# A change to a kernel

A Trainium2 kernel in raw Bass. Each change is traced through the code before it is run; then its result is given, and at the end why.

## The inputs

The reference program's inputs, by name, type and shape:

~~~text
dense_ctx: float32 [512, 16]
ids: int32 [512, 39]
tbl_0: float32 [125000, 16]
tbl_1: float32 [1000, 16]
tbl_2: float32 [1250, 16]
tbl_3: float32 [12500, 16]
tbl_4: float32 [1250, 16]
tbl_5: float32 [1000, 16]
tbl_6: float32 [125000, 16]
tbl_7: float32 [1250, 16]
tbl_8: float32 [1000, 16]
tbl_9: float32 [1000, 16]
tbl_10: float32 [1000, 16]
tbl_11: float32 [12500, 16]
tbl_12: float32 [125000, 16]
tbl_13: float32 [12500, 16]
tbl_14: float32 [1250, 16]
tbl_15: float32 [125000, 16]
tbl_16: float32 [12500, 16]
tbl_17: float32 [1250, 16]
tbl_18: float32 [1250, 16]
tbl_19: float32 [125000, 16]
tbl_20: float32 [1250, 16]
tbl_21: float32 [1250, 16]
tbl_22: float32 [12500, 16]
tbl_23: float32 [1000, 16]
tbl_24: float32 [12500, 16]
tbl_25: float32 [125000, 16]
tbl_26: float32 [1250, 16]
tbl_27: float32 [125000, 16]
tbl_28: float32 [12500, 16]
tbl_29: float32 [125000, 16]
tbl_30: float32 [125000, 16]
tbl_31: float32 [1250, 16]
tbl_32: float32 [1000, 16]
tbl_33: float32 [125000, 16]
tbl_34: float32 [1000, 16]
tbl_35: float32 [125000, 16]
tbl_36: float32 [12500, 16]
tbl_37: float32 [1250, 16]
tbl_38: float32 [12500, 16]
W_top1: float32 [272, 512]
b_top1: float32 [512]
W_top2: float32 [512, 256]
b_top2: float32 [256]
W_top3: float32 [256, 1]
L0_rec_W0: float32 [1521, 128]
L0_rec_W1: float32 [4992, 128]
~~~

## The kernel

This version passes the check below.

~~~python
from contextlib import ExitStack
import concourse.bass as bass
import concourse.mybir as mybir
import numpy as np
F = 39
D = 16
B = 512
O = 128
P = 128
TILES = B // P
SHIFTS = (F + 1) // 2
PER = 3
R = PER * F
PT = -(-SHIFTS // PER)
ROWS = [min(PER, SHIFTS - PER * t) * F for t in range(PT)]
CH = 512
CB = CH // D
CPT = P // CB
CHUNKS = TILES * CPT
SUBS = CH // P
SB = P // D
GW = F + 1
UPC = -(-PT // 2)
UNITS = CHUNKS * UPC
UPT = CPT * UPC
LAG = 2
GOFF = UPC + LAG + 1
GROUPS = [(0, 13), (13, 26), (26, F)]
SPLIT_AT = [4, 9, 12]
X_AT = UPT - 2
S2_STEPS = 12
HID1, HID2, DC = 512, 256, 16
H1T, H2T = HID1 // P, HID2 // P
XJ = 2
PREP = XJ + 2 * CPT
def unit_tiles(p):
    return [t for t in (2 * p, 2 * p + 1) if t < PT]
def build(nc, ids, tables, dense_t, w0_pair, w0_mirror, w1, wt1, bt1, wt2, bt2, wt3, select, ident16, ident32, out):
    f32, bf16, f32r, i32 = mybir.dt.float32, mybir.dt.bfloat16, mybir.dt.float32r, mybir.dt.int32
    ACT, ALU = mybir.ActivationFunctionType, mybir.AluOpType
    ctx = ExitStack()
    with ctx:
        def sb(name, shape, dt=f32):
            return ctx.enter_context(nc.sbuf_tensor(name, shape, dt))
        def bank(name):
            return ctx.enter_context(nc.psum_tensor(name, [P, 512], f32))
        def sem(name):
            return ctx.enter_context(nc.semaphore(name))
        ids_sb = sb("ids_sb", [P, TILES, F], i32)
        emb = sb("emb", [P, TILES, F * D])
        parts = sb("parts", [P, 3, F * D], bf16)
        xs = sb("xs", [R, 2, P, D], bf16)
        xa = sb("xa", [R, 2, P, D])
        sel = sb("sel", [R, PT + 1, R], bf16)
        id16 = sb("id16", [P, P], bf16)
        id32 = sb("id32", [P, P])
        z = sb("z", [R, 2, 2, CH])
        z_hi = sb("z_hi", [R, 3, 2, CH], f32r)
        z_lo = sb("z_lo", [R, 3, 2, CH], f32r)
        w0p = sb("w0p", [R, PT, O])
        w0m = sb("w0m", [R, PT, O])
        w0_hi = sb("w0_hi", [R, PT, O], f32r)
        w0_lo = sb("w0_lo", [R, PT, O], f32r)
        xi = sb("xi", [O, CH])
        xit_hi = sb("xit_hi", [P, 2, CH], f32r)
        xit_lo = sb("xit_lo", [P, 2, CH], f32r)
        xt = sb("xt", [P, 2, 2, SUBS, GW], f32r)
        diag = sb("diag", [P, 2, 2, SUBS, SB, GW], f32r)
        g = sb("g", [O, 2, GW, P])
        w1_sb = sb("w1_sb", [O, F, O])
        z1 = sb("z1", [O, B])
        z2 = sb("z2", [O, B])
        dt_sb = sb("dt_sb", [DC, B])
        wt1_sb = sb("wt1_sb", [P, 2, HID1])
        wt1c_sb = sb("wt1c_sb", [DC, HID1])
        wt2_sb = sb("wt2_sb", [P, H1T, HID2])
        wt3_sb = sb("wt3_sb", [P, H2T])
        bt1_sb = sb("bt1_sb", [P, H1T])
        bt2_sb = sb("bt2_sb", [P, H2T])
        hidden = g[:, 0, :, :].rearrange("p m b -> p (m b)")
        h1 = hidden[:, 0:H1T * B].rearrange("p (k b) -> p k b", b=B)
        h2 = hidden[:, H1T * B:(H1T + H2T) * B].rearrange("p (k b) -> p k b", b=B)
        y_sb = sb("y_sb", [1, B])
        b_bank = [bank(f"b_bank{j}") for j in range(3)]
        l1_bank = bank("l1_bank")
        xit_bank = bank("xit_bank")
        prep_bank = bank("prep_bank")
        g_bank = bank("g_bank")
        s2_bank = bank("s2_bank")
        prep16 = prep_bank[:, :].bitcast(bf16)
        ids_in = sem("ids_in")
        consts_in = sem("consts_in")
        w0_in = sem("w0_in")
        w1_in = sem("w1_in")
        mlp_in = sem("mlp_in")
        gathered = [[sem(f"gathered{bt}_{k}") for k in range(len(GROUPS))] for bt in range(TILES)]
        hi_cast = sem("hi_cast")
        rest1 = sem("rest1")
        mid_cast = sem("mid_cast")
        lo_cast = sem("lo_cast")
        prep_filled = sem("prep_filled")
        prep_taken = sem("prep_taken")
        xt_hi_done = sem("xt_hi_done")
        w0_summed = sem("w0_summed")
        w0_split = sem("w0_split")
        zeroed = sem("zeroed")
        selected = sem("selected")
        product = sem("product")
        rounded = sem("rounded")
        remainder = sem("remainder")
        l1_used = sem("l1_used")
        xi_copied = sem("xi_copied")
        xi_turned = sem("xi_turned")
        xit_hi_done = sem("xit_hi_done")
        xit_lo_done = sem("xit_lo_done")
        diag_in = [sem(f"diag_in{j}") for j in range(2)]
        g_summed = sem("g_summed")
        g_copied = sem("g_copied")
        s2_done = sem("s2_done")
        z_copied = sem("z_copied")
        mlp_mm = sem("mlp_mm")
        mlp_act = sem("mlp_act")
        y_copied = sem("y_copied")
        y_out = sem("y_out")
        block = ctx.enter_context(nc.Block())
        def x_job(bt, k):
            return PREP * bt + k
        def a_job(bt, c):
            return PREP * bt + XJ + 2 * c
        def xt_job(bt, c):
            return PREP * bt + XJ + 1 + 2 * c
        def q_of(u, j=0):
            return u // UPC * PT + 2 * (u % UPC) + j
        GATE = [0, 3 * P, B]
        MLP_MM = H1T + H2T + 1
        @block.gpsimd
        def _(pool):
            pool.wait_ge(ids_in, 16)
            for bt in range(TILES):
                for k, (lo, hi) in enumerate(GROUPS):
                    for f in range(lo, hi):
                        nc.gpsimd.indirect_dma_start(
                            emb[:, bt, f * D:(f + 1) * D], None, tables[f],
                            bass.IndirectOffsetOnAxis(ids_sb[:, bt, f:f + 1], 0)).then_inc(gathered[bt][k], 16)
        @block.sync
        def _(sp):
            sp.dma_start(ids_sb[:], ids).then_inc(ids_in, 16)
            sp.dma_start(w0p[:], w0_pair.rearrange("t p o -> p t o")).then_inc(w0_in, 16)
            sp.dma_start(w0m[:], w0_mirror.rearrange("t p o -> p t o")).then_inc(w0_in, 16)
            sp.dma_start(sel[:], select).then_inc(consts_in, 16)
            sp.dma_start(id16[:], ident16).then_inc(consts_in, 16)
            sp.dma_start(id32[:], ident32).then_inc(consts_in, 16)
            sp.dma_start(w1_sb[:], w1.rearrange("(m n) o -> n m o", n=O)).then_inc(w1_in, 16)
            sp.dma_start(wt1_sb[:], wt1[0:2 * P, :].rearrange("(k p) h -> p k h", p=P)).then_inc(mlp_in, 16)
            sp.dma_start(wt1c_sb[:], wt1[2 * P:2 * P + DC, :]).then_inc(mlp_in, 16)
            sp.dma_start(wt2_sb[:], wt2.rearrange("(k p) h -> p k h", p=P)).then_inc(mlp_in, 16)
            sp.dma_start(wt3_sb[:], wt3).then_inc(mlp_in, 16)
            sp.dma_start(bt1_sb[:], bt1).then_inc(mlp_in, 16)
            sp.dma_start(bt2_sb[:], bt2).then_inc(mlp_in, 16)
            sp.dma_start(dt_sb[:], dense_t).then_inc(mlp_in, 16)
            sp.wait_ge(zeroed, 3)
            for i in range(CHUNKS):
                sp.wait_ge(prep_taken, xt_job(i // CPT, i % CPT) + 1)
                if i >= 2:
                    sp.wait_ge(g_summed, SUBS * (i - 1))
                for b in range(SB):
                    sp.dma_start(diag[b * D:(b + 1) * D, i % 2, :, :, b, :].bitcast(f32),
                                 xt[b * D:(b + 1) * D, i % 2, :, :, :].bitcast(f32)).then_inc(diag_in[i % 2], 16)
            sp.wait_ge(y_copied, 2)
            sp.dma_start(out.rearrange("b o -> o b"), y_sb[:]).then_inc(y_out, 16)
            sp.wait_ge(y_out, 16)
        @block.scalar
        def _(act):
            def cast_hi(bt, k):
                lo, hi = (x * D for x in GROUPS[k])
                act.wait_ge(gathered[bt][k], 16 * (GROUPS[k][1] - GROUPS[k][0]))
                if bt:
                    act.wait_ge(prep_filled, x_job(bt - 1, XJ - 1) + 1)
                nc.scalar.activation(parts[:, 0, lo:hi], emb[:, bt, lo:hi], ACT.Copy).then_inc(hi_cast, 1)
            def cast_mid(bt, k):
                lo, hi = (x * D for x in GROUPS[k])
                act.wait_ge(rest1, len(GROUPS) * bt + k + 1)
                nc.scalar.activation(parts[:, 1, lo:hi], emb[:, bt, lo:hi], ACT.Copy).then_inc(mid_cast, 1)
            def take_x(bt, k):
                act.wait_ge(prep_filled, x_job(bt, k) + 1)
                nc.scalar.activation(
                    xs[:, bt % 2, :, k * D // XJ:(k + 1) * D // XJ],
                    prep16[0:R, :].rearrange("p (d b) -> p b d", b=P),
                    ACT.Copy).then_inc(prep_taken, 1)
            def take_a(bt, c):
                act.wait_ge(prep_filled, a_job(bt, c) + 1)
                nc.scalar.activation(xa[:, bt % 2, c * CB:(c + 1) * CB, :],
                                     prep_bank[0:R, :].rearrange("p (b d) -> p b d", d=D),
                                     ACT.Copy).then_inc(prep_taken, 1)
            def take_xt(bt, c):
                i = bt * CPT + c
                act.wait_ge(prep_filled, xt_job(bt, c) + 1)
                if i >= 2:
                    act.wait_ge(diag_in[i % 2], 16 * SB * (i // 2))
                nc.scalar.activation(xt[:, i % 2, 0, :, 0:F],
                                     prep_bank[:, 0:SUBS * GW].rearrange("p (s m) -> p s m", m=GW)[:, :, 0:F],
                                     ACT.Copy).then_inc(xt_hi_done, 1)
            for k in range(len(GROUPS)):
                cast_hi(0, k)
                cast_mid(0, k)
            for k in range(XJ):
                take_x(0, k)
            take_a(0, 0)
            for s in range(UNITS + GOFF):
                bt, v = divmod(s, UPT)
                if s < UNITS:
                    n = len(unit_tiles(s % UPC))
                    rows = ROWS[unit_tiles(s % UPC)[0]]
                    act.wait_ge(product, q_of(s, n))
                    if s >= 3:
                        act.wait_ge(l1_used, s - 2)
                    nc.scalar.activation(z_hi[0:rows, s % 3, 0:n, :], z[0:rows, s % 2, 0:n, :],
                                         ACT.Copy).then_inc(rounded, 1)
                j = s - GOFF
                if j >= 0:
                    gt = j // (CPT * SUBS)
                    act.wait_ge(g_summed, j + 1)
                    if gt >= 2 and j % (CPT * SUBS) == 0:
                        act.wait_ge(s2_done, gt - 1)
                        act.wait_ge(z_copied, 2 * (gt - 1))
                    b0 = j % (CPT * SUBS) * SB
                    nc.scalar.activation(g[:, gt % 2, :, b0:b0 + SB],
                                         g_bank[:, 0:SB * GW].rearrange("p (b m) -> p m b", m=GW),
                                         ACT.Copy).then_inc(g_copied, 1)
                if s >= UPC + LAG - 1 and (s - UPC - LAG + 1) % UPC == 0 and (s - UPC - LAG + 1) // UPC < CHUNKS:
                    i = (s - UPC - LAG + 1) // UPC
                    act.wait_ge(l1_used, UPC * (i + 1))
                    if i:
                        act.wait_ge(xi_turned, i)
                    nc.scalar.activation(xi[:], l1_bank[:], ACT.Copy).then_inc(xi_copied, 1)
                if s >= UPC + LAG and (s - UPC - LAG) % UPC == 0 and (s - UPC - LAG) // UPC < CHUNKS:
                    i = (s - UPC - LAG) // UPC
                    act.wait_ge(xi_turned, i + 1)
                    if i >= 2:
                        act.wait_ge(g_summed, SUBS * (i - 1))
                    nc.scalar.activation(xit_hi[:, i % 2, :], xit_bank[:], ACT.Copy).then_inc(xit_hi_done, 1)
                if bt < TILES:
                    if v % UPC == 1:
                        take_xt(bt, v // UPC)
                    if v % UPC == 2 and v // UPC < CPT - 1:
                        take_a(bt, v // UPC + 1)
                if bt + 1 < TILES:
                    for k, at in enumerate(SPLIT_AT):
                        if v == at:
                            cast_hi(bt + 1, k)
                        if v == at + 1:
                            cast_mid(bt + 1, k)
                    if v in (X_AT, X_AT + 1):
                        take_x(bt + 1, v - X_AT)
                    if v == X_AT + 1:
                        take_a(bt + 1, 0)
                if s == UNITS + GOFF - 1:
                    act.wait_ge(mlp_in, 16 * 7)
            def relus(m, w, first, n, bias):
                lo, hi = GATE[m:m + 2]
                for k in range(n):
                    act.wait_ge(mlp_mm, MLP_MM * m + first + k + 1)
                    nc.scalar.activation(w[:, k, lo:hi], b_bank[(first + k) % 3][:, 0:hi - lo], ACT.Relu,
                                         bias=bias[:, k:k + 1]).then_inc(mlp_act, 1)
            for m in range(2):
                relus(m, h1, 0, H1T, bt1_sb)
                relus(m, h2, H1T, H2T, bt2_sb)
        @block.vector
        def _(dve):
            def rest_hi(bt, k):
                lo, hi = (x * D for x in GROUPS[k])
                dve.wait_ge(hi_cast, len(GROUPS) * bt + k + 1)
                nc.vector.tensor_sub(emb[:, bt, lo:hi], emb[:, bt, lo:hi], parts[:, 0, lo:hi]).then_inc(rest1, 1)
            def rest_mid(bt, k):
                lo, hi = (x * D for x in GROUPS[k])
                dve.wait_ge(mid_cast, len(GROUPS) * bt + k + 1)
                if bt:
                    dve.wait_ge(prep_filled, x_job(bt - 1, XJ - 1) + 1)
                nc.vector.tensor_sub(parts[:, 2, lo:hi], emb[:, bt, lo:hi], parts[:, 1, lo:hi]).then_inc(lo_cast, 1)
            nc.vector.memset(diag[:].bitcast(f32), 0.0).then_inc(zeroed, 1)
            nc.vector.memset(xt[:, :, 0, :, F:GW].bitcast(f32), 1.0).then_inc(zeroed, 1)
            nc.vector.memset(xt[:, :, 1, :, F:GW].bitcast(f32), 0.0).then_inc(zeroed, 1)
            dve.wait_ge(w0_in, 32)
            nc.vector.tensor_add(w0p[:], w0p[:], w0m[:]).then_inc(w0_summed, 1)
            dve.wait_ge(w0_summed, 1)
            nc.vector.tensor_copy(w0_hi[:], w0p[:]).then_inc(w0_summed, 1)
            dve.wait_ge(w0_summed, 2)
            nc.vector.tensor_sub(w0_lo[:], w0p[:], w0_hi[:].bitcast(f32)).then_inc(w0_split, 1)
            for k in range(len(GROUPS)):
                rest_hi(0, k)
                rest_mid(0, k)
            def low(u):
                n = len(unit_tiles(u % UPC))
                rows = ROWS[unit_tiles(u % UPC)[0]]
                dve.wait_ge(rounded, u + 1)
                if u >= 3:
                    dve.wait_ge(l1_used, u - 2)
                nc.vector.tensor_sub(z_lo[0:rows, u % 3, 0:n, :], z[0:rows, u % 2, 0:n, :],
                                     z_hi[0:rows, u % 3, 0:n, :].bitcast(f32)).then_inc(remainder, 1)
            for s in range(UNITS + GOFF):
                bt, v = divmod(s, UPT)
                if s < UNITS:
                    c = v // UPC
                    if s >= 2:
                        dve.wait_ge(remainder, s - 1)
                        dve.wait_ge(rounded, s - 1)
                    if s % UPC == 0:
                        dve.wait_ge(prep_taken, a_job(bt, c) + 1)
                    for j, t in enumerate(unit_tiles(s % UPC)):
                        q = q_of(s, j)
                        dve.wait_ge(selected, q + 1)
                        nc.vector.tensor_tensor(
                            z[0:ROWS[t], s % 2, j, :],
                            xa[0:ROWS[t], bt % 2, c * CB:(c + 1) * CB, :].rearrange("p b d -> p (b d)"),
                            b_bank[q % 3][0:ROWS[t], :], ALU.mult).then_inc(product, 1)
                if 1 <= s <= UNITS:
                    low(s - 1)
                if s >= UPC + LAG and (s - UPC - LAG) % UPC == 0 and (s - UPC - LAG) // UPC < CHUNKS:
                    i = (s - UPC - LAG) // UPC
                    dve.wait_ge(xit_hi_done, i + 1)
                    if i >= 2:
                        dve.wait_ge(g_summed, SUBS * (i - 1))
                    nc.vector.tensor_sub(xit_lo[:, i % 2, :], xit_bank[:],
                                         xit_hi[:, i % 2, :].bitcast(f32)).then_inc(xit_lo_done, 1)
                if bt < TILES and v % UPC == 1:
                    i = bt * CPT + v // UPC
                    dve.wait_ge(xt_hi_done, i + 1)
                    if i >= 2:
                        dve.wait_ge(diag_in[i % 2], 16 * SB * (i // 2))
                    nc.vector.tensor_sub(xt[:, i % 2, 1, :, 0:F],
                                         prep_bank[:, 0:SUBS * GW].rearrange("p (s m) -> p s m", m=GW)[:, :, 0:F],
                                         xt[:, i % 2, 0, :, 0:F].bitcast(f32)).then_inc(prep_taken, 1)
                if bt + 1 < TILES:
                    for k, at in enumerate(SPLIT_AT):
                        if v == at:
                            rest_hi(bt + 1, k)
                        if v == at + 1:
                            rest_mid(bt + 1, k)
                done = (s - GOFF - UPT - S2_STEPS + 1)
                if done >= 0 and done % UPT == 0 and done // UPT < TILES - 1:
                    copy_z(nc, dve, done // UPT, g, z1, z2, s2_bank, g_copied, s2_done, z_copied)
            copy_z(nc, dve, TILES - 1, g, z1, z2, s2_bank, g_copied, s2_done, z_copied)
            for m in range(2):
                lo, hi = GATE[m:m + 2]
                dve.wait_ge(mlp_mm, MLP_MM * (m + 1))
                nc.vector.tensor_copy(y_sb[:, lo:hi], l1_bank[0:1, lo:hi]).then_inc(y_copied, 1)
        @block.tensor
        def _(pe):
            def turn_x(bt, k):
                if bt or k:
                    pe.wait_ge(prep_taken, x_job(bt, k))
                if k == 0:
                    pe.wait_ge(lo_cast, len(GROUPS) * (bt + 1))
                for j in range(D // XJ):
                    last = nc.tensor.transpose(prep16[0:R, j * P:(j + 1) * P],
                                               parts[:, :, :].rearrange("p k (m d) -> p (k m) d", d=D)[:, :, k * D // XJ + j],
                                               id16[:])
                last.then_inc(prep_filled, 1)
            def columns(bt, c):
                return xs[:, bt % 2, c * CB:(c + 1) * CB, :].rearrange("p b d -> p (b d)")
            def fill_a(bt, c):
                pe.wait_ge(prep_taken, a_job(bt, c))
                nc.tensor.matmul(prep_bank[0:R, :], sel[:, PT, :], columns(bt, c),
                                 start=True, stop=True).then_inc(prep_filled, 1)
            def turn_a(bt, c):
                pe.wait_ge(prep_taken, xt_job(bt, c))
                for r in range(SUBS):
                    b0 = c * CB + r * SB
                    last = nc.tensor.transpose(prep_bank[:, r * GW:(r + 1) * GW],
                                               xa[0:GW, bt % 2, b0:b0 + SB, :].rearrange("p b d -> p (b d)"),
                                               id32[0:GW, 0:GW])
                last.then_inc(prep_filled, 1)
            def layer1(u):
                i, p = divmod(u, UPC)
                pe.wait_ge(remainder, u + 1)
                if p == 0 and i:
                    pe.wait_ge(xi_copied, i)
                for j, t in enumerate(unit_tiles(p)):
                    k = ROWS[t]
                    first, final = t == 0, t == PT - 1
                    nc.tensor.matmul(l1_bank[:], w0_hi[0:k, t, :], z_hi[0:k, u % 3, j, :], start=first, stop=False)
                    nc.tensor.matmul(l1_bank[:], w0_hi[0:k, t, :], z_lo[0:k, u % 3, j, :], start=False, stop=False)
                    last = nc.tensor.matmul(l1_bank[:], w0_lo[0:k, t, :], z_hi[0:k, u % 3, j, :],
                                            start=False, stop=final)
                last.then_inc(l1_used, 1)
            def turn_xi(i):
                pe.wait_ge(xi_copied, i + 1)
                if i:
                    pe.wait_ge(xit_lo_done, i)
                for r in range(SUBS):
                    last = nc.tensor.transpose(xit_bank[:, r * P:(r + 1) * P], xi[:, r * P:(r + 1) * P], id32[:])
                last.then_inc(xi_turned, 1)
            def g_block(j):
                i, r = divmod(j, SUBS)
                if r == 0:
                    pe.wait_ge(xit_lo_done, i + 1)
                    pe.wait_ge(diag_in[i % 2], 16 * SB * (i // 2 + 1))
                if j:
                    pe.wait_ge(g_copied, j)
                x_hi, x_lo = (diag[:, i % 2, h, r, :, :].rearrange("p b m -> p (b m)") for h in range(2))
                y_hi, y_lo = (w[:, i % 2, r * P:(r + 1) * P] for w in (xit_hi, xit_lo))
                o = g_bank[:, 0:SB * GW]
                nc.tensor.matmul(o, y_hi, x_hi, start=True, stop=False)
                nc.tensor.matmul(o, y_hi, x_lo, start=False, stop=False)
                nc.tensor.matmul(o, y_lo, x_hi, start=False, stop=True).then_inc(g_summed, 1)
            def layer2(bt, first, end):
                if first == 0:
                    pe.wait_ge(g_copied, CPT * SUBS * (bt + 1))
                    if bt:
                        pe.wait_ge(z_copied, 2 * bt)
                for m in range(first, end):
                    last = nc.tensor.matmul(s2_bank[:, 0:P], w1_sb[:, m, :], g[:, bt % 2, m, :],
                                            start=m == 0, stop=m == F - 1)
                if end == F:
                    last.then_inc(s2_done, 1)
            def mlp1(m, k):
                lo, hi = GATE[m:m + 2]
                used = (H1T + H2T) * m + k
                if used >= 3:
                    pe.wait_ge(mlp_act, used - 2)
                o = b_bank[k % 3][:, 0:hi - lo]
                h = slice(k * P, (k + 1) * P)
                nc.tensor.matmul(o, wt1c_sb[:, h], dt_sb[:, lo:hi], start=True, stop=False)
                nc.tensor.matmul(o, wt1_sb[:, 0, h], z1[:, lo:hi], start=False, stop=False)
                nc.tensor.matmul(o, wt1_sb[:, 1, h], z2[:, lo:hi], start=False, stop=True).then_inc(mlp_mm, 1)
            def mlp2(m):
                lo, hi = GATE[m:m + 2]
                pe.wait_ge(mlp_act, (H1T + H2T) * m + H1T)
                for k in range(H2T):
                    for kk in range(H1T):
                        last = nc.tensor.matmul(b_bank[(H1T + k) % 3][:, 0:hi - lo], wt2_sb[:, kk, k * P:(k + 1) * P],
                                                h1[:, kk, lo:hi], start=kk == 0, stop=kk == H1T - 1)
                    last.then_inc(mlp_mm, 1)
            def mlp3(m):
                lo, hi = GATE[m:m + 2]
                pe.wait_ge(mlp_act, (H1T + H2T) * (m + 1))
                if m:
                    pe.wait_ge(y_copied, 1)
                for k in range(H2T):
                    last = nc.tensor.matmul(l1_bank[0:1, lo:hi], wt3_sb[:, k:k + 1], h2[:, k, lo:hi],
                                            start=k == 0, stop=k == H2T - 1)
                last.then_inc(mlp_mm, 1)
            pe.wait_ge(consts_in, 48)
            for k in range(XJ):
                turn_x(0, k)
            fill_a(0, 0)
            pe.wait_ge(w0_split, 1)
            pe.wait_ge(w1_in, 16)
            share = [F * k // S2_STEPS for k in range(S2_STEPS + 1)]
            for s in range(UNITS + GOFF):
                bt, v = divmod(s, UPT)
                if s < UNITS:
                    for j, t in enumerate(unit_tiles(s % UPC)):
                        q = q_of(s, j)
                        if q >= 3:
                            pe.wait_ge(product, q - 2)
                        nc.tensor.matmul(b_bank[q % 3][0:ROWS[t], :], sel[:, t, 0:ROWS[t]], columns(bt, v // UPC),
                                         start=True, stop=True).then_inc(selected, 1)
                if s == UNITS:
                    pe.wait_ge(mlp_in, 16 * 7)
                if LAG <= s < UNITS + LAG:
                    layer1(s - LAG)
                if s >= UPC + LAG and (s - UPC - LAG) % UPC == 0 and (s - UPC - LAG) // UPC < CHUNKS:
                    turn_xi((s - UPC - LAG) // UPC)
                if s >= GOFF:
                    g_block(s - GOFF)
                tile, k = divmod(s - GOFF - UPT, UPT)
                if tile >= 0 and k < S2_STEPS:
                    layer2(tile, share[k], share[k + 1])
                if bt < TILES:
                    if v % UPC == 1:
                        turn_a(bt, v // UPC)
                    if v % UPC == 2 and v // UPC < CPT - 1:
                        fill_a(bt, v // UPC + 1)
                if bt + 1 < TILES:
                    if v in (X_AT, X_AT + 1):
                        turn_x(bt + 1, v - X_AT)
                    if v == X_AT + 1:
                        fill_a(bt + 1, 0)
            pe.wait_ge(z_copied, 2 * (TILES - 1))
            for k in range(H1T):
                mlp1(0, k)
            layer2(TILES - 1, 0, F)
            mlp2(0)
            mlp3(0)
            pe.wait_ge(z_copied, 2 * TILES)
            for k in range(H1T):
                mlp1(1, k)
            mlp2(1)
            mlp3(1)
def copy_z(nc, dve, bt, g, z1, z2, s2_bank, g_copied, s2_done, z_copied):
    cols = slice(bt * P, (bt + 1) * P)
    dve.wait_ge(g_copied, CPT * SUBS * (bt + 1))
    nc.vector.tensor_copy(z1[:, cols], g[:, bt % 2, F, :]).then_inc(z_copied, 1)
    dve.wait_ge(s2_done, bt + 1)
    nc.vector.tensor_copy(z2[:, cols], s2_bank[:, 0:P]).then_inc(z_copied, 1)
def _pair_rows():
    n = np.arange(F)
    pair = np.zeros((PT, R), np.int64)
    mirror = np.full((PT, R), -1, np.int64)
    for k in range(SHIFTS):
        t, j = divmod(k, PER)
        m = (n + k) % F
        pair[t, j * F:(j + 1) * F] = n * F + m
        if k:
            mirror[t, j * F:(j + 1) * F] = m * F + n
    return pair, mirror
def _selections():
    s = np.zeros((R, PT + 1, R), np.float32)
    for t in range(PT + 1):
        for j in range(PER):
            for n in range(F):
                m = n if t == PT else (n + PER * t + j) % F
                s[m::F, t, j * F + n] = 1.0
    return s
def kernel(**inputs):
    import concourse.bacc as bacc
    import ml_dtypes
    from concourse.bass_utils import run_bass_kernel_spmd
    a = {k: np.asarray(v) for k, v in inputs.items()}
    pair, mirror = _pair_rows()
    w0 = a["L0_rec_W0"]
    w0_pair = np.zeros((PT, R, O), w0.dtype)
    w0_mirror = np.zeros((PT, R, O), w0.dtype)
    for t in range(PT):
        w0_pair[t, :ROWS[t]] = w0[pair[t, :ROWS[t]]]
        has = mirror[t] >= 0
        w0_mirror[t, has] = w0[mirror[t][has]]
    arrays = {
        "ids": np.ascontiguousarray(a["ids"].reshape(TILES, P, F).transpose(1, 0, 2)),
        "dense_t": np.ascontiguousarray(a["dense_ctx"].T),
        "w0_pair": w0_pair,
        "w0_mirror": w0_mirror,
        "w1": a["L0_rec_W1"],
        "wt1": a["W_top1"],
        "bt1": np.ascontiguousarray(a["b_top1"].reshape(H1T, P).T),
        "wt2": a["W_top2"],
        "bt2": np.ascontiguousarray(a["b_top2"].reshape(H2T, P).T),
        "wt3": np.ascontiguousarray(a["W_top3"].reshape(H2T, P).T),
        "select": _selections().astype(ml_dtypes.bfloat16),
        "ident16": np.eye(P, dtype=ml_dtypes.bfloat16),
        "ident32": np.eye(P, dtype=np.float32),
    }
    arrays.update({f"tbl_{f}": a[f"tbl_{f}"] for f in range(F)})
    nc = bacc.Bacc("TRN2", target_bir_lowering=False, num_devices=1)
    aps = {k: nc.dram_tensor(k, v.shape, mybir.dt.from_np(v.dtype), kind="ExternalInput").ap()
           for k, v in arrays.items()}
    tables = [aps.pop(f"tbl_{f}") for f in range(F)]
    out = nc.dram_tensor("y", (B, 1), mybir.dt.float32, kind="ExternalOutput").ap()
    build(nc, tables=tables, out=out, **aps)
    return run_bass_kernel_spmd(nc, [arrays], core_ids=[0]).results[0]["y"]
~~~

## The check

Each version is built for the chip and then run in the instruction-level simulator with its race detector on. The run must end, and the outputs must be finite and agree with the reference within bounds. A version can fail by a data race, a semaphore race, a deadlock, NaN or inf, wrong values, a read of memory that it has not written, or a refusal by the build. The simulator fills memory that was never written with NaN and refuses most reads of bytes that still belong to an earlier tile.

## Change 1, to the kernel above

~~~diff
--- before.py
+++ after.py
@@ -20,21 +20,27 @@
 SUBS = CH // P
 SB = P // D
 GW = F + 1
-UPC = -(-PT // 2)
-UNITS = CHUNKS * UPC
-UPT = CPT * UPC
-LAG = 2
-GOFF = UPC + LAG + 1
+STEPS = CHUNKS * PT
+SPT = CPT * PT
+LAG = 5
+RING = LAG + 2
 GROUPS = [(0, 13), (13, 26), (26, F)]
-SPLIT_AT = [4, 9, 12]
-X_AT = UPT - 2
-S2_STEPS = 12
+COPY_XI = PT - 1 + LAG
+TURN_XI = COPY_XI + 2
+G_AT = [TURN_XI + 2 + r for r in (0, 2, 3, 5)]
+TURN_A = 3
+FILL_A = 4
+LAST = STEPS - PT + G_AT[-1] + 1
+SPLIT_AT = [8, 15, 23]
+X_AT = 25
+S2_AT = SPT - PT + G_AT[-1] + 1
 HID1, HID2, DC = 512, 256, 16
 H1T, H2T = HID1 // P, HID2 // P
 XJ = 2
 PREP = XJ + 2 * CPT
-def unit_tiles(p):
-    return [t for t in (2 * p, 2 * p + 1) if t < PT]
+def chunk_at(s, offset):
+    i, rest = divmod(s - offset, PT)
+    return i if rest == 0 and 0 <= i < CHUNKS else None
 def build(nc, ids, tables, dense_t, w0_pair, w0_mirror, w1, wt1, bt1, wt2, bt2, wt3, select, ident16, ident32, out):
     f32, bf16, f32r, i32 = mybir.dt.float32, mybir.dt.bfloat16, mybir.dt.float32r, mybir.dt.int32
     ACT, ALU = mybir.ActivationFunctionType, mybir.AluOpType
@@ -54,9 +60,9 @@
         sel = sb("sel", [R, PT + 1, R], bf16)
         id16 = sb("id16", [P, P], bf16)
         id32 = sb("id32", [P, P])
-        z = sb("z", [R, 2, 2, CH])
-        z_hi = sb("z_hi", [R, 3, 2, CH], f32r)
-        z_lo = sb("z_lo", [R, 3, 2, CH], f32r)
+        z = sb("z", [R, 3, CH])
+        z_hi = sb("z_hi", [R, RING, CH], f32r)
+        z_lo = sb("z_lo", [R, RING, CH], f32r)
         w0p = sb("w0p", [R, PT, O])
         w0m = sb("w0m", [R, PT, O])
         w0_hi = sb("w0_hi", [R, PT, O], f32r)
@@ -129,8 +135,8 @@
             return PREP * bt + XJ + 2 * c
         def xt_job(bt, c):
             return PREP * bt + XJ + 1 + 2 * c
-        def q_of(u, j=0):
-            return u // UPC * PT + 2 * (u % UPC) + j
+        def g_place(j):
+            return l1_bank if j >= SUBS * (CHUNKS - 1) and j % 2 else g_bank
         GATE = [0, 3 * P, B]
         MLP_MM = H1T + H2T + 1
         @block.gpsimd
@@ -206,44 +212,46 @@
             for k in range(XJ):
                 take_x(0, k)
             take_a(0, 0)
-            for s in range(UNITS + GOFF):
-                bt, v = divmod(s, UPT)
-                if s < UNITS:
-                    n = len(unit_tiles(s % UPC))
-                    rows = ROWS[unit_tiles(s % UPC)[0]]
-                    act.wait_ge(product, q_of(s, n))
-                    if s >= 3:
-                        act.wait_ge(l1_used, s - 2)
-                    nc.scalar.activation(z_hi[0:rows, s % 3, 0:n, :], z[0:rows, s % 2, 0:n, :],
-                                         ACT.Copy).then_inc(rounded, 1)
-                j = s - GOFF
-                if j >= 0:
-                    gt = j // (CPT * SUBS)
-                    act.wait_ge(g_summed, j + 1)
-                    if gt >= 2 and j % (CPT * SUBS) == 0:
-                        act.wait_ge(s2_done, gt - 1)
-                        act.wait_ge(z_copied, 2 * (gt - 1))
-                    b0 = j % (CPT * SUBS) * SB
-                    nc.scalar.activation(g[:, gt % 2, :, b0:b0 + SB],
-                                         g_bank[:, 0:SB * GW].rearrange("p (b m) -> p m b", m=GW),
-                                         ACT.Copy).then_inc(g_copied, 1)
-                if s >= UPC + LAG - 1 and (s - UPC - LAG + 1) % UPC == 0 and (s - UPC - LAG + 1) // UPC < CHUNKS:
-                    i = (s - UPC - LAG + 1) // UPC
-                    act.wait_ge(l1_used, UPC * (i + 1))
-                    if i:
-                        act.wait_ge(xi_turned, i)
-                    nc.scalar.activation(xi[:], l1_bank[:], ACT.Copy).then_inc(xi_copied, 1)
-                if s >= UPC + LAG and (s - UPC - LAG) % UPC == 0 and (s - UPC - LAG) // UPC < CHUNKS:
-                    i = (s - UPC - LAG) // UPC
-                    act.wait_ge(xi_turned, i + 1)
-                    if i >= 2:
-                        act.wait_ge(g_summed, SUBS * (i - 1))
-                    nc.scalar.activation(xit_hi[:, i % 2, :], xit_bank[:], ACT.Copy).then_inc(xit_hi_done, 1)
-                if bt < TILES:
-                    if v % UPC == 1:
-                        take_xt(bt, v // UPC)
-                    if v % UPC == 2 and v // UPC < CPT - 1:
-                        take_a(bt, v // UPC + 1)
+            def round_z(s):
+                rows = ROWS[s % PT]
+                act.wait_ge(product, s + 1)
+                if s >= RING:
+                    act.wait_ge(l1_used, s - RING + 1)
+                nc.scalar.activation(z_hi[0:rows, s % RING, :], z[0:rows, s % 3, :], ACT.Copy).then_inc(rounded, 1)
+            def take_g(j):
+                bt, block = divmod(j, CPT * SUBS)
+                act.wait_ge(g_summed, j + 1)
+                if bt >= 2 and block == 0:
+                    act.wait_ge(s2_done, bt - 1)
+                    act.wait_ge(z_copied, 2 * (bt - 1))
+                nc.scalar.activation(g[:, bt % 2, :, block * SB:(block + 1) * SB],
+                                     g_place(j)[:, 0:SB * GW].rearrange("p (b m) -> p m b", m=GW),
+                                     ACT.Copy).then_inc(g_copied, 1)
+            def take_xi(i):
+                act.wait_ge(l1_used, PT * (i + 1))
+                if i:
+                    act.wait_ge(xi_turned, i)
+                nc.scalar.activation(xi[:], l1_bank[:], ACT.Copy).then_inc(xi_copied, 1)
+            def round_xit(i):
+                act.wait_ge(xi_turned, i + 1)
+                if i >= 2:
+                    act.wait_ge(g_summed, SUBS * (i - 1))
+                nc.scalar.activation(xit_hi[:, i % 2, :], xit_bank[:], ACT.Copy).then_inc(xit_hi_done, 1)
+            for s in range(LAST):
+                bt, v = divmod(s, SPT)
+                if s < STEPS:
+                    round_z(s)
+                for r, at in enumerate(G_AT):
+                    if (i := chunk_at(s, at)) is not None:
+                        take_g(SUBS * i + r)
+                if (i := chunk_at(s, COPY_XI)) is not None:
+                    take_xi(i)
+                if (i := chunk_at(s, TURN_XI)) is not None:
+                    round_xit(i)
+                if (i := chunk_at(s, TURN_A)) is not None:
+                    take_xt(i // CPT, i % CPT)
+                if (i := chunk_at(s, FILL_A)) is not None and (i + 1) % CPT:
+                    take_a(bt, v // PT + 1)
                 if bt + 1 < TILES:
                     for k, at in enumerate(SPLIT_AT):
                         if v == at:
@@ -252,10 +260,9 @@
                             cast_mid(bt + 1, k)
                     if v in (X_AT, X_AT + 1):
                         take_x(bt + 1, v - X_AT)
-                    if v == X_AT + 1:
+                    if v == SPT - 1:
                         take_a(bt + 1, 0)
-                if s == UNITS + GOFF - 1:
-                    act.wait_ge(mlp_in, 16 * 7)
+            act.wait_ge(mlp_in, 16 * 7)
             def relus(m, w, first, n, bias):
                 lo, hi = GATE[m:m + 2]
                 for k in range(n):
@@ -289,56 +296,59 @@
             for k in range(len(GROUPS)):
                 rest_hi(0, k)
                 rest_mid(0, k)
-            def low(u):
-                n = len(unit_tiles(u % UPC))
-                rows = ROWS[unit_tiles(u % UPC)[0]]
-                dve.wait_ge(rounded, u + 1)
-                if u >= 3:
-                    dve.wait_ge(l1_used, u - 2)
-                nc.vector.tensor_sub(z_lo[0:rows, u % 3, 0:n, :], z[0:rows, u % 2, 0:n, :],
-                                     z_hi[0:rows, u % 3, 0:n, :].bitcast(f32)).then_inc(remainder, 1)
-            for s in range(UNITS + GOFF):
-                bt, v = divmod(s, UPT)
-                if s < UNITS:
-                    c = v // UPC
-                    if s >= 2:
-                        dve.wait_ge(remainder, s - 1)
-                        dve.wait_ge(rounded, s - 1)
-                    if s % UPC == 0:
-                        dve.wait_ge(prep_taken, a_job(bt, c) + 1)
-                    for j, t in enumerate(unit_tiles(s % UPC)):
-                        q = q_of(s, j)
-                        dve.wait_ge(selected, q + 1)
-                        nc.vector.tensor_tensor(
-                            z[0:ROWS[t], s % 2, j, :],
-                            xa[0:ROWS[t], bt % 2, c * CB:(c + 1) * CB, :].rearrange("p b d -> p (b d)"),
-                            b_bank[q % 3][0:ROWS[t], :], ALU.mult).then_inc(product, 1)
-                if 1 <= s <= UNITS:
-                    low(s - 1)
-                if s >= UPC + LAG and (s - UPC - LAG) % UPC == 0 and (s - UPC - LAG) // UPC < CHUNKS:
-                    i = (s - UPC - LAG) // UPC
-                    dve.wait_ge(xit_hi_done, i + 1)
-                    if i >= 2:
-                        dve.wait_ge(g_summed, SUBS * (i - 1))
-                    nc.vector.tensor_sub(xit_lo[:, i % 2, :], xit_bank[:],
-                                         xit_hi[:, i % 2, :].bitcast(f32)).then_inc(xit_lo_done, 1)
-                if bt < TILES and v % UPC == 1:
-                    i = bt * CPT + v // UPC
-                    dve.wait_ge(xt_hi_done, i + 1)
-                    if i >= 2:
-                        dve.wait_ge(diag_in[i % 2], 16 * SB * (i // 2))
-                    nc.vector.tensor_sub(xt[:, i % 2, 1, :, 0:F],
-                                         prep_bank[:, 0:SUBS * GW].rearrange("p (s m) -> p s m", m=GW)[:, :, 0:F],
-                                         xt[:, i % 2, 0, :, 0:F].bitcast(f32)).then_inc(prep_taken, 1)
+            def multiply(s):
+                i, t = divmod(s, PT)
+                bt, c = divmod(i, CPT)
+                rows = ROWS[t]
+                if s >= 3:
+                    dve.wait_ge(remainder, s - 2)
+                    dve.wait_ge(rounded, s - 2)
+                if t == 0:
+                    dve.wait_ge(prep_taken, a_job(bt, c) + 1)
+                dve.wait_ge(selected, s + 1)
+                nc.vector.tensor_tensor(z[0:rows, s % 3, :],
+                                        xa[0:rows, bt % 2, c * CB:(c + 1) * CB, :].rearrange("p b d -> p (b d)"),
+                                        b_bank[s % 3][0:rows, :], ALU.mult).then_inc(product, 1)
+            def rest_z(s):
+                rows = ROWS[s % PT]
+                dve.wait_ge(rounded, s + 1)
+                if s >= RING:
+                    dve.wait_ge(l1_used, s - RING + 1)
+                nc.vector.tensor_sub(z_lo[0:rows, s % RING, :], z[0:rows, s % 3, :],
+                                     z_hi[0:rows, s % RING, :].bitcast(f32)).then_inc(remainder, 1)
+            def rest_xit(i):
+                dve.wait_ge(xit_hi_done, i + 1)
+                if i >= 2:
+                    dve.wait_ge(g_summed, SUBS * (i - 1))
+                nc.vector.tensor_sub(xit_lo[:, i % 2, :], xit_bank[:],
+                                     xit_hi[:, i % 2, :].bitcast(f32)).then_inc(xit_lo_done, 1)
+            def rest_xt(i):
+                dve.wait_ge(xt_hi_done, i + 1)
+                if i >= 2:
+                    dve.wait_ge(diag_in[i % 2], 16 * SB * (i // 2))
+                nc.vector.tensor_sub(xt[:, i % 2, 1, :, 0:F],
+                                     prep_bank[:, 0:SUBS * GW].rearrange("p (s m) -> p s m", m=GW)[:, :, 0:F],
+                                     xt[:, i % 2, 0, :, 0:F].bitcast(f32)).then_inc(prep_taken, 1)
+            for s in range(LAST):
+                bt, v = divmod(s, SPT)
+                if s < STEPS:
+                    multiply(s)
+                if 1 <= s <= STEPS:
+                    rest_z(s - 1)
+                if (i := chunk_at(s, TURN_XI)) is not None:
+                    rest_xit(i)
+                if (i := chunk_at(s, TURN_A)) is not None:
+                    rest_xt(i)
                 if bt + 1 < TILES:
                     for k, at in enumerate(SPLIT_AT):
                         if v == at:
                             rest_hi(bt + 1, k)
                         if v == at + 1:
                             rest_mid(bt + 1, k)
-                done = (s - GOFF - UPT - S2_STEPS + 1)
-                if done >= 0 and done % UPT == 0 and done // UPT < TILES - 1:
-                    copy_z(nc, dve, done // UPT, g, z1, z2, s2_bank, g_copied, s2_done, z_copied)
+                tile, k = divmod(s - S2_AT, SPT)
+                if k == SPT - 1 and 0 <= tile < TILES - 2:
+                    copy_z(nc, dve, tile, g, z1, z2, s2_bank, g_copied, s2_done, z_copied)
+            copy_z(nc, dve, TILES - 2, g, z1, z2, s2_bank, g_copied, s2_done, z_copied)
             copy_z(nc, dve, TILES - 1, g, z1, z2, s2_bank, g_copied, s2_done, z_copied)
             for m in range(2):
                 lo, hi = GATE[m:m + 2]
@@ -370,19 +380,16 @@
                                                xa[0:GW, bt % 2, b0:b0 + SB, :].rearrange("p b d -> p (b d)"),
                                                id32[0:GW, 0:GW])
                 last.then_inc(prep_filled, 1)
-            def layer1(u):
-                i, p = divmod(u, UPC)
-                pe.wait_ge(remainder, u + 1)
-                if p == 0 and i:
+            def layer1(s):
+                i, t = divmod(s, PT)
+                k = ROWS[t]
+                pe.wait_ge(remainder, s + 1)
+                if t == 0 and i:
                     pe.wait_ge(xi_copied, i)
-                for j, t in enumerate(unit_tiles(p)):
-                    k = ROWS[t]
-                    first, final = t == 0, t == PT - 1
-                    nc.tensor.matmul(l1_bank[:], w0_hi[0:k, t, :], z_hi[0:k, u % 3, j, :], start=first, stop=False)
-                    nc.tensor.matmul(l1_bank[:], w0_hi[0:k, t, :], z_lo[0:k, u % 3, j, :], start=False, stop=False)
-                    last = nc.tensor.matmul(l1_bank[:], w0_lo[0:k, t, :], z_hi[0:k, u % 3, j, :],
-                                            start=False, stop=final)
-                last.then_inc(l1_used, 1)
+                nc.tensor.matmul(l1_bank[:], w0_hi[0:k, t, :], z_hi[0:k, s % RING, :], start=t == 0, stop=False)
+                nc.tensor.matmul(l1_bank[:], w0_hi[0:k, t, :], z_lo[0:k, s % RING, :], start=False, stop=False)
+                nc.tensor.matmul(l1_bank[:], w0_lo[0:k, t, :], z_hi[0:k, s % RING, :],
+                                 start=False, stop=t == PT - 1).then_inc(l1_used, 1)
             def turn_xi(i):
                 pe.wait_ge(xi_copied, i + 1)
                 if i:
@@ -395,11 +402,13 @@
                 if r == 0:
                     pe.wait_ge(xit_lo_done, i + 1)
                     pe.wait_ge(diag_in[i % 2], 16 * SB * (i // 2 + 1))
-                if j:
+                if j >= SUBS * (CHUNKS - 1) + 2:
+                    pe.wait_ge(g_copied, j - 1)
+                elif j and j != SUBS * (CHUNKS - 1) + 1:
                     pe.wait_ge(g_copied, j)
                 x_hi, x_lo = (diag[:, i % 2, h, r, :, :].rearrange("p b m -> p (b m)") for h in range(2))
                 y_hi, y_lo = (w[:, i % 2, r * P:(r + 1) * P] for w in (xit_hi, xit_lo))
-                o = g_bank[:, 0:SB * GW]
+                o = g_place(j)[:, 0:SB * GW]
                 nc.tensor.matmul(o, y_hi, x_hi, start=True, stop=False)
                 nc.tensor.matmul(o, y_hi, x_lo, start=False, stop=False)
                 nc.tensor.matmul(o, y_lo, x_hi, start=False, stop=True).then_inc(g_summed, 1)
@@ -446,37 +455,35 @@
             fill_a(0, 0)
             pe.wait_ge(w0_split, 1)
             pe.wait_ge(w1_in, 16)
-            share = [F * k // S2_STEPS for k in range(S2_STEPS + 1)]
-            for s in range(UNITS + GOFF):
-                bt, v = divmod(s, UPT)
-                if s < UNITS:
-                    for j, t in enumerate(unit_tiles(s % UPC)):
-                        q = q_of(s, j)
-                        if q >= 3:
-                            pe.wait_ge(product, q - 2)
-                        nc.tensor.matmul(b_bank[q % 3][0:ROWS[t], :], sel[:, t, 0:ROWS[t]], columns(bt, v // UPC),
-                                         start=True, stop=True).then_inc(selected, 1)
-                if s == UNITS:
-                    pe.wait_ge(mlp_in, 16 * 7)
-                if LAG <= s < UNITS + LAG:
+            share = [F * k // SPT for k in range(SPT + 1)]
+            for s in range(LAST):
+                bt, v = divmod(s, SPT)
+                if s < STEPS:
+                    if s >= 3:
+                        pe.wait_ge(product, s - 2)
+                    rows = ROWS[s % PT]
+                    nc.tensor.matmul(b_bank[s % 3][0:rows, :], sel[:, s % PT, 0:rows], columns(bt, v // PT),
+                                     start=True, stop=True).then_inc(selected, 1)
+                if LAG <= s < STEPS + LAG:
                     layer1(s - LAG)
-                if s >= UPC + LAG and (s - UPC - LAG) % UPC == 0 and (s - UPC - LAG) // UPC < CHUNKS:
-                    turn_xi((s - UPC - LAG) // UPC)
-                if s >= GOFF:
-                    g_block(s - GOFF)
-                tile, k = divmod(s - GOFF - UPT, UPT)
-                if tile >= 0 and k < S2_STEPS:
+                if (i := chunk_at(s, TURN_XI)) is not None:
+                    turn_xi(i)
+                for r, at in enumerate(G_AT):
+                    if (i := chunk_at(s, at)) is not None:
+                        g_block(SUBS * i + r)
+                tile, k = divmod(s - S2_AT, SPT)
+                if 0 <= tile < TILES - 1:
                     layer2(tile, share[k], share[k + 1])
-                if bt < TILES:
-                    if v % UPC == 1:
-                        turn_a(bt, v // UPC)
-                    if v % UPC == 2 and v // UPC < CPT - 1:
-                        fill_a(bt, v // UPC + 1)
+                if (i := chunk_at(s, TURN_A)) is not None:
+                    turn_a(i // CPT, i % CPT)
+                if (i := chunk_at(s, FILL_A)) is not None and (i + 1) % CPT:
+                    fill_a(bt, v // PT + 1)
                 if bt + 1 < TILES:
                     if v in (X_AT, X_AT + 1):
                         turn_x(bt + 1, v - X_AT)
-                    if v == X_AT + 1:
+                    if v == SPT - 1:
                         fill_a(bt + 1, 0)
+            pe.wait_ge(mlp_in, 16 * 7)
             pe.wait_ge(z_copied, 2 * (TILES - 1))
             for k in range(H1T):
                 mlp1(0, k)
~~~

### Trace

1. Inventory, in diff order.
   - Constants: units of two pair tiles become single steps. PT=7, CPT=4, CHUNKS=16, STEPS=112, SPT=28, LAG=5, RING=7, COPY_XI=11, TURN_XI=13, G_AT=[15,17,18,20], LAST=112-7+20+1=126, S2_AT=42. `chunk_at` replaces the modulus tests.
   - Buffers: `z` has 3 slots; `z_hi` and `z_lo` have 7.
   - `q_of` is replaced by `g_place`, which puts odd blocks of the last chunk in `l1_bank`.
   - Scalar: `round_z`, `take_g`, `take_xi`, `round_xit`; `take_a(bt + 1, 0)` at v=27; the `mlp_in` wait after the loop.
   - Vector: `multiply`, `rest_z`, `rest_xit`, `rest_xt`; `copy_z` for tiles 0 and 1 in the loop, 2 and 3 after.
   - Tensor: one-tile `layer1`, new `g_copied` waits, `layer2` over 28 steps, `mlp_in` wait after the loop.

2. Space. `z` goes from 8192 to 6144 bytes per partition, `z_hi` and `z_lo` from 12288 to 14336 each: net +2048. The sum of all tensors is 203392 bytes against about 212992 usable. It fits by 9600. Banks stay at 3+5=8.

3. Names. `q_of`, `unit_tiles`, `UPC`, `UNITS` and `S2_STEPS` have no remaining user. In `take_g`, `block` is local to that function, so the decorators still see the outer one. For s below the offset, `divmod` gives a negative i and `chunk_at` returns None.

4. `z` slots. `multiply(s)` writes slot s%3 after `remainder, s - 2` and `rounded, s - 2`, so both readers of step s-3 are finished. At s=3 the counts are 1 and 1. `rest_z` reads what Vector itself wrote; it waits `rounded, s + 1`, and that rounding waited `product, s + 1`, so the same-engine read is fenced. Trips: s=0 writes slot 0, s=111 writes slot 0 and `rest_z(111)` runs at step 112, allowed by `1 <= s <= STEPS`.

5. `z_hi`/`z_lo` ring. At s=7, slot 0 is rewritten after `l1_used, 1`, meaning `layer1(0)` is complete; that increment sits on its third matmul. `layer1` waited `remainder`, so the earlier Vector read of `z_hi` is covered too. Could the wait block? `layer1(s-7)` is issued in Tensor step s-2, earlier than Scalar step s. RING equals PT, so slot 6 always has 78 rows and no unwritten row is read.

6. `b_bank`. The selection at s reuses bank s%3 after `product, s - 2`, the multiply of s-3. At s=111 that is 109, the multiply of 108, same bank 0. It does not depend on later work.

7. `l1_bank` and `xi`. `layer1(7i)` in Tensor step 7i+5 waits `xi_copied, i`, issued in Scalar step 7i+4, which waits `l1_used, 7i`, from Tensor step 7i+4. No cycle. `take_xi` waits `xi_turned, i` before rewriting `xi`. For i=15: Scalar step 116, `l1_used` 112, Tensor step 116.

8. `xit_bank`. `turn_xi(i)` at 13+7i waits `xit_lo_done, i`, from Vector step 6+7i. Scalar and Vector read the bank one after the other through `xit_hi_done`. Slot reuse waits `g_summed, SUBS * (i - 1)`; chunk i-2 ends in Tensor step 7i+6, before 7i+13.

9. Prep jobs. Tensor order per tile: turn_a at v=3,10,17,24, fill_a at 4,11,18, turn_x at 25,26, fill_a of the next tile at 27. This matches the numbering X0,X1,A0,XT0,A1,XT1,A2,XT2,A3,XT3. Does `turn_x(bt+1,0)` at v=25 get its inputs? It needs `lo_cast` from `rest_mid` at v=24 and `prep_taken` from `rest_xt` at v=24: both are earlier. Next-tile selections at step 28 read `xs` after fill_a waited for both `take_x`. `xs` and `xa` for tile bt+1 reuse slots of bt-1, whose selections and multiplies finished before the `product` counts Scalar has passed.

10. Splits. `cast_hi` at v=8, 15, 23 and `cast_mid` at 9, 16, 24 match Vector's order. `cast_hi` still waits for the previous tile's transposes. Within a step, Scalar's `round_z(s)` needs `multiply(s)`, which Vector issues first, so Vector's wait on `hi_cast` is not circular.

11. `diag`. SP issues chunk i after `g_summed, SUBS * (i - 1)`, reached in Tensor step 7i+6; `g_block(4i)` waits for it at 7i+15. `take_xt(i)` needs the DMAs of i-2, which need `g_summed` 4(i-3), reached at step 7i-8. Increments of chunk i+2 cannot begin before the waits on chunk i have passed, since both `g_summed` and `prep_taken` gate them.

12. `g_place`. Blocks 60, 61, 62, 63 run at steps 120, 122, 123, 125.
    - 60 goes to `g_bank` and waits `g_copied, 60`.
    - 61 goes to `l1_bank` with no `g_copied` wait. Is the bank free? `turn_xi(15)` at step 118 waited `xi_copied, 16`, and all `layer1` calls ended at 116.
    - 62 waits `g_copied, 61`: `g_bank` was drained of 60.
    - 63 waits `g_copied, 62`: `l1_bank` was drained of 61.
    Scalar reads one bank while Tensor writes the other. Each block begins with `start=True`. `mlp3(0)` writes `l1_bank` later, after `layer2(TILES - 1, 0, F)` waited `g_copied, 64`.

13. `layer2`. Shares start 0,1,2 and end 37,39, so none is empty and `first == 0` occurs once. Tile 0: steps 42 to 69, needing `g_copied` 16, from Scalar step 41. Tile 1: 70 to 97, needing 32 (step 69) and `z_copied` 2 (Vector step 69, fed by `s2_done` of Tensor step 69). Tile 2: 98 to 125, needing 48 (step 97) and `z_copied` 4. It ends exactly at LAST-1.

14. `g` reuse. `take_g(32)` at step 71 waits `s2_done` 1 and `z_copied` 2, both from step 69. `take_g(48)` at 99 waits for those of 97. In range.

15. Tail. Vector runs `copy_z` of 2, then 3. Tensor waits `mlp_in` 112 and `z_copied` 6, so `z1` and `z2` columns 0:384 exist. The h1/h2 alias takes 3072 of slot 0's 5120 elements; the `z_copied` 6 wait means both readers of tile 2 in slot 0 are done before any relu. Tile 3 lives in slot 1. `mlp1(0,3)` needs one relu, and Scalar reaches it after `take_g(63)`, which depends only on Tensor step 125. Scalar's own `mlp_in` wait precedes the bias reads.

16. Weighing. No unordered access, cycle or missing write was found. The arithmetic per tile is the same three products in the same order. The riskiest new access is block 61 into `l1_bank` without a `g_copied` wait; it is closed by `pe.wait_ge(xi_copied, i + 1)` in `turn_xi(15)`, and the pair after it by `pe.wait_ge(g_copied, j - 1)`. The forecast is that the version passes.

Verdict before the run: it passes the check (chance of passing: 93 in 100).

### Result

The version passed the check.

## Why change 1 passed

A near version failed with a data race:

~~~text
PsumBankConflict: PSUM bank conflict (core 0): PE WRITE(b_bank0) and the earlier Activation READ(b_bank0) both use PSUM bank 0, partitions 0-31, and nothing orders them: the earlier instruction is Activation instruction #272 and engine PE is only synchronized with Activation instructions through #270.
Prior Instruction I-1405 : ACT Activation wait:S[g_summed]>=64 out=[dt.float32@g_set+5240:[[10240, 128], [128, 40], [1, 8]]] in=[dt.float32@b_bank0_set:[[512, 128], [1, 40], [40, 8]], 0, 1, 0] func=ActivationFunctionType.Copy  update:S[g_copied]++1
[cut]
~~~

From that version to this one:

~~~diff
--- before.py
+++ after.py
@@ -137,5 +137,5 @@
             return PREP * bt + XJ + 1 + 2 * c
         def g_place(j):
-            return b_bank[0] if j >= SUBS * (CHUNKS - 1) and j % 2 else g_bank
+            return l1_bank if j >= SUBS * (CHUNKS - 1) and j % 2 else g_bank
         GATE = [0, 3 * P, B]
         MLP_MM = H1T + H2T + 1
@@ -405,7 +405,5 @@
                 if j >= SUBS * (CHUNKS - 1) + 2:
                     pe.wait_ge(g_copied, j - 1)
-                elif j == SUBS * (CHUNKS - 1) + 1:
-                    pe.wait_ge(product, STEPS)
-                elif j:
+                elif j and j != SUBS * (CHUNKS - 1) + 1:
                     pe.wait_ge(g_copied, j)
                 x_hi, x_lo = (diag[:, i % 2, h, r, :, :].rearrange("p b m -> p (b m)") for h in range(2))
~~~

The easiest place to break is the second bank for the last chunk's odd blocks, 61 and 63. `g_place` gives them `l1_bank`.

Before block 61, that bank must be free. `turn_xi(15)` runs `pe.wait_ge(xi_copied, i + 1)` at step 118, after the last `layer1` at step 116. Block 63 waits `g_copied` 62, so block 61 has been copied out.

Afterwards, the next writer of `l1_bank` is `mlp3(0)`. It is issued after `layer2(TILES - 1, 0, F)`, whose `pe.wait_ge(g_copied, CPT * SUBS * (bt + 1))` asks for 64, the copy of block 63.

The near version put these blocks in `b_bank[0]`. Its message names an Activation read of `b_bank0` that waits `g_summed` 64, which is `take_g(63)`. Tensor was synchronized only through #270, which fits the `g_copied` 62 wait before block 63. The PE write is not identified; it is likely `mlp1(0, 0)`, issued before that `layer2` call, since `z_copied` 6 does not cover the copy of block 63.

The deciding rule comes from the message and the PSUM page: two engines on one bank and quadrant must be ordered.

The trace in hindsight. The forecast was right. Step 12 decided it: it covers the bank before block 61, between the odd blocks, and before `mlp3(0)` through the `g_copied` 64 wait. Step 16 names only the entry waits as the risk; the near run shows that the exit, the next writer after block 63, was the tight side. Step 12 had already closed that side. The recounts agree: 203392 bytes, blocks at steps 120, 122, 123 and 125, and `layer2` for tile 2 at steps 98 to 125. The pass settles the ring, prep and deadlock checks for the simulator; a chip run is not run.

To carry over. When a PSUM bank is borrowed near a kernel's end, find the next writer of that bank in the tail and check that its engine has already waited for the last borrowed read, as well as checking that the bank was free at the start.
